# A change to a kernel

A Trainium2 kernel in Tile. Each change is traced through the code before it is run; then its result is given, and at the end why.

## The inputs

From the reference program:

~~~python
kernel_name = 'mk_gnn_ffn_d1_gnn_r8_89cf0d'
~~~

The reference program's inputs, by name, type and shape:

~~~text
x: float32 [6250, 256]
src: int32 [100000]
dst: int32 [100000]
L0_gnn_W_w: float32 [256, 256]
L0_gnn_W_b: float32 [256]
L0_gnn_a: float32 [256]
L0_ffn_W1: float32 [256, 1024]
L0_ffn_b1: float32 [1024]
L0_ffn_Wg: float32 [1024, 8]
L0_ffn_bg: float32 [8]
L0_ffn_Wd: float32 [8, 1024, 256]
L0_ffn_bd: float32 [8, 256]
~~~

## The kernel

This version passes the check below. Parts that the changes do not touch are left out, as marked.

~~~python
import struct
from contextlib import ExitStack
import concourse.bass as bass
import concourse.tile as tile
from concourse import mybir
from concourse.bass import ds
from concourse.masks import make_identity
from concourse._compat import with_exitstack
F32 = mybir.dt.float32
BF16 = mybir.dt.bfloat16
I32 = mybir.dt.int32
U16 = mybir.dt.uint16
# ... lines 13 to 20 left out
P = 128
# ... lines 22 to 43 left out
):
    nc = tc.nc
    N, C = x.shape
# ... lines 47 to 49 left out
    H = HC // D
    HID = W1.shape[1]
    NX = Wg.shape[1]
    KC = C // P
    KH = HID // P
    EPS = 1e-5
    SLOPE = 0.2
    NB = -(-N // P)
# ... lines 58 to 62 left out
    HB, HK = 2, 4
    HOT = HB * P
# ... lines 65 to 74 left out
    FB = 4
    NPH = -(-(NB - 1) // FB) + 1
    G = P // 4
# ... lines 78 to 92 left out
    waiting = dram.tile([PAIRS, P, 2, C], F32, name="waiting")
# ... lines 94 to 119 left out
    nc.vector.tensor_scalar(iota_p128, iota_p, float(P), None, op0=ALU.add)
# ... lines 121 to 129 left out
    hot_x = const.tile([P, HB, TW], F32, name="hot_x")
    hot_e = const.tile([P, HB, 2, H], F32, name="hot_e")
# ... lines 132 to 153 left out
    with ExitStack() as edges:
        edges.enter_context(tc.manual_schedule())
        plan = []
        def at(slot, place, fn, *args):
            plan.append((slot, place, len(plan), fn, args))
        kp = edges.enter_context(tc.tile_pool(name="keyp", bufs=2))
        gp = edges.enter_context(tc.tile_pool(name="gath", bufs=4))
        ep = edges.enter_context(tc.tile_pool(name="edge", bufs=2))
        fc = edges.enter_context(tc.tile_pool(name="ffnc", bufs=1))
        fw = edges.enter_context(tc.tile_pool(name="ffnw", bufs=2))
# ... lines 164 to 168 left out
        nc.vector.tensor_scalar(iota_ps, iota_r, float(P), None, op0=ALU.add)
# ... lines 170 to 262 left out
        bufs = [None] + [keyb if i % 2 == 0 else keya[:, :ES] for i in range(len(steps))]
# ... lines 264 to 403 left out
        def hot_terms():
            for g in range(HB):
# ... lines 406 to 467 left out
        def weights():
            pre.close()
            wts = edges.enter_context(tc.tile_pool(name="wts", bufs=1))
            wt["w1"] = wts.tile([P, KC, HID], F32, name="w1_sb")
            nc.sync.dma_start(out=wt["w1"], in_=W1.rearrange("(k p) f -> p k f", p=P))
            wt["b1"] = wts.tile([P, KH], F32, name="b1_sb")
            wt["wg"] = wts.tile([P, KH, G], F32, name="wg_sb")
            nc.vector.memset(wt["wg"], 0.0)
            with nc.allow_non_contiguous_dma(reason="small loads"):
                nc.sync.dma_start(out=wt["b1"], in_=b1.rearrange("(j p) -> p j", p=P))
                nc.sync.dma_start(out=wt["wg"][:, :, :NX], in_=Wg.rearrange("(j p) e -> p j e", p=P))
            wt["bg"] = wts.tile([P, NX], F32, name="bg_bc")
            nc.sync.dma_start(out=wt["bg"], in_=bg.partition_broadcast(P))
            wt["wd"] = wts.tile([P, NX * KH * C], F32, name="wd_sb")
            wt["fold"] = wts.tile([P, NX], F32, name="fold")
            nc.vector.memset(wt["fold"], 0.0)
            for g in range(4):
                nc.vector.tensor_add(wt["fold"], wt["fold"], ident[:, g * G:g * G + NX])
        def expert_weights(e):
            wdv = wt["wd"].rearrange("p (e j c) -> p e j c", e=NX, c=C)
            nc.sync.dma_start(out=wdv[:, e], in_=Wd[e].rearrange("(j p) c -> p j c", p=P))
        def expert_bias():
            wt["v"] = fw.tile([P, NX * C // P], F32, name="bd_v", bufs=1)
            nc.sync.dma_start(out=wt["v"], in_=bd.rearrange("e c -> (e c)").rearrange("(p c) -> p c", p=P))
        def bias_thirds():
            v, w = wt["v"], NX * C // P
# ... lines 494 to 501 left out
        wt = {}
        at(1, 80, weights)
        at(1, 81, expert_bias)
        at(3, 81, bias_thirds)
        at(6, 81, bias_rows)
        for e in range(NX):
            at(3 + 3 * e, 80, expert_weights, e)
        for e in range(NX + 1):
            at(26 + 12 * (NX - e), 80, lambda e=e: nc.sync.dma_start(out=by_expert[e * CAP:e * CAP + P, :], in_=empty))
        win, kept, rows, own, sums, res = {}, {}, {}, {}, {}, {}
        def window(b):
            win[b] = kp.tile([P, WIN], I32, name="win")
            seen["latest"] = "win"
            nc.gpsimd.indirect_dma_start(
                out=win[b], out_offset=None, in_=keys[:, :],
                in_offset=bass.IndirectOffsetOnAxis(ap=first[:, b:b + 1], axis=1))
        def measure(b):
            w = win[b].bitcast(F32)
            mine = kp.tile([P, WIN - HK], F32, name="mine")
            mark = 0x40000000 + ((b + 1) << 21)
            c1 = cnt[:, b:b + 1]
            c2 = kp.tile([P, 1], F32, name="c2")
            nc.vector.tensor_scalar(mine, w[:, HK:], of_bits(mark), None, op0=ALU.is_lt, op1=ALU.add, accum_out=c1)
            nc.vector.tensor_scalar(mine, w[:, HK:], of_bits(mark + (HOT << 8)), None,
                                    op0=ALU.is_lt, op1=ALU.add, accum_out=c2)
            nc.vector.tensor_scalar(c2, c2, c1, float(HK), op0=ALU.subtract, op1=ALU.min)
            nc.vector.scalar_tensor_tensor(first_f[:, b + 1:b + 2], c1, first_f[:, b:b + 1], c2,
                                           op0=ALU.add, op1=ALU.add)
            nc.vector.tensor_copy(first[:, b + 1:b + 2], first_f[:, b + 1:b + 2])
            over = kp.tile([P, 1], BF16, name="over")
            nc.vector.tensor_scalar(over, c1, float(-ND), 0.0, op0=ALU.add, op1=ALU.max)
            dsti = kp.tile([P, T], I32, name="dsti", bufs=5)
            nc.vector.tensor_scalar(dsti[:, :ND], win[b][:, HK:HK + ND], 8, 0x1FFF,
                                    op0=ALU.logical_shift_right, op1=ALU.bitwise_and)
            kept[b] = {"over": over, "dsti": dsti}
        def prefix(b):
            p_o = kept[b]["po"] = pff.tile([P, 512], F32, name="pf")[:, :3]
            over = kept[b].pop("over")
            for i, m in enumerate((before_bf, ones_bf, upto_bf)):
                nc.tensor.matmul(p_o[:, i:i + 1], m, over, start=True, stop=True)
        def prefix_out(b):
            nc.scalar.copy(late[:, b, :], kept[b].pop("po"))
            rest = kept[b]["rest"] = kp.tile([P, NR + 1], F32, name="rest")
            nc.scalar.copy(rest[:, NR:], late[:, b, 0:1])
        def split(b):
            w = win.pop(b)
            rest_i = kp.tile([P, NR], I32, name="rest_i")
            nc.vector.tensor_single_scalar(rest_i, w[:, HK + ND:], 0x1FFFFF, op=ALU.bitwise_and)
            nc.vector.tensor_scalar(kept[b]["rest"][:, :NR], rest_i, float(1 << 21), None, op0=ALU.add)
            pick = kp.tile([P, NS], F32, name="pick", bufs=1)
            nc.vector.tensor_scalar(pick, iota_s, late[:, b, 0:1], None, op0=ALU.is_ge)
            nc.vector.scalar_tensor_tensor(pick, iota_s, late[:, b, 2:3], pick, op0=ALU.is_lt, op1=ALU.mult)
            place_i = kp.tile([P, HK + ND], I32, name="place_i")
            nc.vector.tensor_single_scalar(place_i, w[:, :HK + ND], 255, op=ALU.bitwise_and)
            loc = kp.tile([P, T], F32, name="loc", bufs=5)
            nc.vector.scalar_tensor_tensor(loc[:, :ND], iota_r[:, :ND], cnt[:, b:b + 1], place_i[:, HK:],
                                           op0=ALU.is_lt, op1=ALU.mult)
            hot_i = kp.tile([P, HK], I32, name="hot_i")
            nc.vector.tensor_single_scalar(hot_i, w[:, :HK], 8, op=ALU.logical_shift_right)
            pair = kp.tile([P, HK], F32, name="pair")
            nc.vector.tensor_scalar(pair, hot_i, float(0x400000 + (b << 13)), None, op0=ALU.subtract)
            kept[b].update(loc=loc, pick=pick, pair=pair, place=place_i)
        def pick_pairs(b):
            pair, place_i = kept[b].pop("pair"), kept[b].pop("place")
            d, p = kept[b]["both"] = [kp.tile([P, HK, w], BF16, name=n, bufs=1) for n, w in (("dests", HOT), ("places", P))]
            for r in range(HK):
                nc.vector.tensor_scalar(d[:, r, :], iota_bf, pair[:, r:r + 1], None, op0=ALU.is_equal)
            nc.vector.tensor_tensor(p, iota_bf[:, P:2 * P].unsqueeze(1).to_broadcast([P, HK, P]),
                                    place_i[:, :HK].unsqueeze(2).to_broadcast([P, HK, P]), op=ALU.is_equal)
        def count_pairs(b):
            d, p = kept[b].pop("both")
            pc = kept[b]["pc"] = kept[b]["ps"][:, 256:256 + HOT].rearrange("p (g s) -> p g s", g=HB)
            for g in range(HB):
                for r in range(HK):
                    nc.tensor.matmul(pc[:, g, :], d[:, r, g * P:(g + 1) * P], p[:, r, :],
                                     start=(r == 0), stop=(r == HK - 1))
        def load_terms(b):
            tm = kept[b]["tm"] = ep.tile([P, 2, H, P], F32, name="tm", bufs=1)
            nc.sync.dma_start(out=tm.rearrange("p a h s -> p (a h s)"),
                              in_=terms[b * 2 * H:(b + 1) * 2 * H, :].rearrange("r s -> (r s)").partition_broadcast(P))
# ... lines 582 to 588 stand in the diff
                                         scale=hot_e[:, g, i, h:h + 1])
        def weigh_pairs(b):
            kept[b].pop("tm")
            wt = kept[b]["wt"]
            v = [wt[:, i].rearrange("p g h s -> p (g h s)") for i in range(2)]
            nc.vector.tensor_max(v[0], v[0], v[1])
            nc.vector.tensor_mul(wt[:, 0], wt[:, 0], kept[b].pop("pc").unsqueeze(2).to_broadcast([P, HB, H, P]))
        def add_pairs(b):
            wt = kept[b].pop("wt")
            for g in range(HB):
                for h in range(H):
                    hs = slice(h * (D + 1), (h + 1) * (D + 1))
                    nc.tensor.matmul(sums[b][:, hs], wt[:, 0, g, h, :], hot_x[:, g, hs], start=False, stop=False)
        def judge():
            nc.vector.tensor_scalar(cnt, cnt, float(WIN - HK - 1), None, op0=ALU.is_gt, op1=ALU.max,
                                    accum_out=bad[:, 0:1])
            nc.vector.tensor_scalar(cnt, late[:, :, 1], float(NS), None, op0=ALU.is_gt, op1=ALU.max,
                                    accum_out=bad[:, 1:2])
            nc.vector.tensor_scalar(den_all, den_all, TINY, None, op0=ALU.is_le, op1=ALU.max,
                                    accum_out=bad[:, 3:4])
            p_bad = pff.tile([P, 512], F32, name="pf")[:1, :4]
            nc.tensor.matmul(p_bad, ones, bad, start=True, stop=True)
            odd_f = fc.tile([1, 1], F32, name="odd_f")
            nc.vector.tensor_reduce(odd_f, p_bad, AX.X, ALU.max)
            nc.vector.tensor_tensor(odd_f, odd_f, over, op=ALU.max)
            nc.vector.tensor_scalar(odd, odd_f, 0.0, None, op0=ALU.is_gt)
        def gather_late(b):
            k = kept[b]
            k["pm"] = ps2.tile([P, 512], F32, name="pm")
            pk = k["pm"][:, :NC * (NR + 1)].rearrange("p (c r) -> p c r", c=NC)
            for c in range(NC):
                nc.tensor.matmul(pk[:, c, :], k["pick"][:, c * P:(c + 1) * P], k["rest"], start=True, stop=True)
        def choose(b):
            k = kept[b]
            loc, dsti = k["loc"], k["dsti"]
            pk = k["pm"][:, :NC * (NR + 1)].rearrange("p (c r) -> p c r", c=NC)
            col = kp.tile([P, NC], F32, name="col")
            nc.vector.tensor_sub(col, slot_of, pk[:, :, NR])
            hit = kp.tile([P, NC, NR], F32, name="hit")
            nc.vector.tensor_tensor(hit, iota_s[:, :NR].unsqueeze(1).to_broadcast([P, NC, NR]),
                                    col.unsqueeze(2).to_broadcast([P, NC, NR]), op=ALU.is_equal)
            nc.vector.tensor_mul(hit, hit, pk[:, :, :NR])
            got = kp.tile([P, NC], F32, name="got")
            nc.vector.tensor_reduce(got, hit, AX.X, ALU.add)
            got_i = kp.tile([P, NC], I32, name="got_i")
            nc.vector.tensor_copy(got_i, got)
            nc.vector.tensor_scalar(dsti[:, ND:], got_i, 8, 0x1FFF, op0=ALU.logical_shift_right, op1=ALU.bitwise_and)
            nc.vector.tensor_single_scalar(got_i, got_i, 255, op=ALU.bitwise_and)
            nc.vector.tensor_copy(loc[:, ND:], got_i)
        def spread(b):
            k = kept[b]
            pl = k.pop("pm")[:T, 512 - P:]
            nc.tensor.transpose(pl, k["loc"], ident)
            lT = kp.tile([T, P], BF16, name="lT")
            nc.scalar.copy(lT, pl)
            lrow = dram4.tile([T, P], BF16, name="lrow")
            nc.sync.dma_start(out=lrow, in_=lT)
            k["lbc"] = kp.tile([P, T * P], BF16, name="lbc", bufs=1)
            nc.sync.dma_start(out=k["lbc"], in_=lrow.rearrange("t p -> (t p)").partition_broadcast(P))
        def compare(b):
            lbc = kept[b]["lbc"]
            nc.vector.tensor_scalar(lbc, lbc, iota_p128, None, op0=ALU.is_equal)
        def factors(b):
            k = kept[b]
            k["ps"] = ps2.tile([P, 512], F32, name="pm")
            p_s = k["ps"][:, :T * 2 * H * 3].rearrange("p (t c) -> p t c", t=T)
            lbc = k.pop("lbc")
            for t in range(T):
                nc.tensor.matmul(p_s[:, t], lbc[:, t * P:(t + 1) * P],
                                 src_term[:, b].rearrange("p a i -> p (a i)"), start=True, stop=True)
        def factor_sums(b):
            k = kept[b]
            k["fs"] = ep.tile([P, T, 2 * H], F32, name="fs")
            p_s = k["ps"][:, :T * 2 * H * 3].rearrange("p (t a i) -> p t a i", t=T, i=3)
            nc.vector.tensor_reduce(k["fs"], p_s, AX.X, ALU.add)
        def fetch(b, q):
            wg = gp.tile([P, HT, TW], F32, name="wg")
            seen["latest"] = "wg"
            for t in range(QS[q], QS[q + 1]):
                nc.gpsimd.indirect_dma_start(
                    out=wg[:, t - QS[q], :], out_offset=None, in_=table[:, :],
                    in_offset=bass.IndirectOffsetOnAxis(ap=kept[b]["dsti"][:, t:t + 1], axis=0))
            rows[b, q] = [wg]
        def owned(b):
            r = rows_of(b)
            own[b] = ep.tile([P, C], F32, name="own", bufs=1)
# ... lines 675 to 678 left out
        def compare_back(b, q):
            hot = ep.tile([P, HT, P], F32, name="hot", bufs=3)
            n = QS[q + 1] - QS[q]
            nc.vector.tensor_tensor(hot[:, :n], iota_ps.unsqueeze(1).to_broadcast([P, n, P]),
                                    kept[b]["loc"][:, QS[q]:QS[q + 1]].unsqueeze(2).to_broadcast([P, n, P]),
                                    op=ALU.is_equal)
            rows[b, q].append(hot)
        def weigh(b, q):
# ... lines 687 to 691 left out
            fe = ep.tile([P, HT, 2, H], F32, name="fe")[:, :n]
            wgv = wg.rearrange("p t (a c) -> p t a c", a=2)
            nc.vector.tensor_mul(fe, kept[b]["fs"][:, ts, :].rearrange("p t (a h) -> p t a h", a=2), wgv[:, :, :, D:])
# ... lines 695 to 704 left out
        def finish(b):
            kept.pop(b)
# ... lines 707 to 718 left out
            den = ep.tile([P, H], F32, name="den")
# ... lines 720 to 725 left out
            st = ep.tile([P, 6], F32, name="st2")
# ... lines 727 to 767 left out
        def hidden(xT, n, js):
            w = n * P
            for j in js:
                ph = pff.tile([P, 512], F32, name="pf")
                for k in range(KC):
                    nc.tensor.matmul(ph[:, :w], wt["w1"][:, k, j * P:(j + 1) * P], xT[:, k, :w],
                                     start=(k == 0), stop=(k == KC - 1))
                nc.scalar.activation(hT[:, j, :w], ph[:, :w], AF.Gelu, bias=wt["b1"][:, j:j + 1])
# ... lines 776 to 797 left out
        def g_logits(k):
            w = len(blocks_of(k)) * P
            plg = res[k]["plg"] = pff.tile([P, 512], F32, name="pf")
            for j in range(KH):
                g = j % 4
                nc.tensor.matmul(plg[g * G:(g + 1) * G, :w], wt["wg"][:, j, :], hT[:, j, :w],
# ... lines 804 to 808 left out
        def g_fold(k):
            lgT = res[k].pop("lgT")
            pl = res[k]["pl"] = pff.tile([P, 512], F32, name="pf")
            for n, _ in enumerate(blocks_of(k)):
                nc.tensor.matmul(pl[:, n * NX:(n + 1) * NX], lgT[:, n * P:(n + 1) * P], wt["fold"], start=True, stop=True)
        def g_bias(k):
            n = len(blocks_of(k))
            res[k]["lg"] = fw.tile([P, FB, NX], F32, name="lg")
            nc.vector.tensor_add(res[k]["lg"][:, :n],
                                 res[k].pop("pl")[:, :n * NX].rearrange("p (b e) -> p b e", e=NX),
                                 wt["bg"].unsqueeze(1).to_broadcast([P, n, NX]))
# ... lines 820 to 861 left out
            at = fw.tile([P, FB + 1, NX], F32, name="at")
# ... lines 863 to 881 left out
        def g_rows(k, i):
            row = res[k]["row", i] = room(k == NPH - 1 and i > 1)
# ... lines 884 to 925 left out
            nc.vector.tensor_mul(spare, spare, past[:, :, NX])
            nc.vector.tensor_add(tab_f[:, 1, :], tab_f[:, 1, :], spare)
            nc.vector.tensor_scalar(tab_f[:, 0, :], tab_f[:, 0, :], float(NX - 1), None, op0=ALU.min)
            who = res[k]["who"] = fw.tile([1, NMAX, 2], I32, name="who")
            nc.vector.tensor_scalar(who[:, :n, 0], tab_f[:1, 0, :], float(KH * C), None, op0=ALU.mult)
            nc.vector.tensor_scalar(who[:, :n, 1], tab_f[:1, 0, :], float(C), None, op0=ALU.mult)
            where = res[k]["where"] = fw.tile([P, NMAX], I32, name="where")
            if not last:
                nc.vector.tensor_scalar(where[:, :n], tab_f[:, 1, :], float(P), None, op0=ALU.mult)
                yield
                return
            nc.vector.tensor_mul(pickd, which, count.unsqueeze(1).to_broadcast([P, n, NX]))
            end = tab_f[:, 0, :]
            nc.vector.tensor_reduce(end, pickd, AX.X, ALU.add)
            nc.vector.scalar_tensor_tensor(end, past[:, :, NX], float(SPARE + P), end, op0=ALU.mult, op1=ALU.add)
            base = tab_f[:, 1, :]
            nc.vector.tensor_scalar(base, base, float(P), None, op0=ALU.mult)
            nc.vector.scalar_tensor_tensor(end, end, float(-P), base, op0=ALU.add, op1=ALU.min)
            nc.vector.tensor_copy(where[:, :n], end)
            again = res[k]["again"] = spare
            nc.vector.tensor_sub(again, base, end)
            nc.vector.tensor_scalar(again, again, iota_p, float(N), op0=ALU.is_gt, op1=ALU.mult)
            yield
        def w_load(k, i):
            sr = res[k]["sr", i] = room(k == NPH - 1 or k == NPH - 2 and i in (2, 3))
            _, ro = nc.values_load_multi_w_load_instructions(
                res[k]["where"][0:1, i:i + 1], engines=[SP], min_val=0, max_val=SPARE,
                skip_runtime_bounds_check_because="a tile of a list, or the spare tile")
            nc.sync.dma_start(out=sr, in_=by_expert[ds(ro[0], P), :])
        def w_turn(k, i):
            sr = res[k]["sr", i]
            for h in range(2):
                half = res[k]["half", i, h] = fw.tile([P, 4, P], F32, name="half", bufs=3)
                turn_half(half.rearrange("p j t -> p (j t)"), lambda j: sr[:, j * P:(j + 1) * P], h)
        def w_expert(k, i):
            who = res[k]["who"]
            reason = "an expert's number, at most NX - 1"
            _, wo = nc.values_load_multi_w_load_instructions(
                who[0:1, i, 0:1], engines=[PE], min_val=0, max_val=(NX - 1) * KH * C,
                skip_runtime_bounds_check_because=reason)
            _, bo = nc.values_load_multi_w_load_instructions(
                who[0:1, i, 1:2], engines=[PE], min_val=0, max_val=(NX - 1) * C,
                skip_runtime_bounds_check_because=reason)
            py = res[k]["py", i] = pff.tile([P, 512], F32, name="pf")
            nc.tensor.matmul(py[:, :C], ones_bf[:3, :], bd3[:, ds(bo[0], C)], start=True, stop=False)
            for j in range(KH):
                nc.tensor.matmul(py[:, :C], res[k]["half", i, j // 4][:, j % 4, :],
                                 wt["wd"][:, ds(wo[0] + j * C, C)], start=False, stop=(j == KH - 1))
            for h in range(2):
                res[k].pop(("half", i, h))
        def w_out(k, i):
            sr = res[k].pop(("sr", i))
            idx = res[k]["idx", i] = (put_off_idx[:, len(put_off):len(put_off) + 1] if k < NPH - 2 else
                                      fw.tile([P, 1], I32, name="idx"))
            if "again" in res[k]:
                nc.vector.tensor_add(idx, sr[:, HID + C + 1:], res[k]["again"][:, i:i + 1])
            else:
                nc.vector.tensor_copy(idx, sr[:, HID + C + 1:])
            y = res[k]["y", i] = fw.tile([P, C], F32, name="y", bufs=2)
            nc.vector.scalar_tensor_tensor(y, res[k].pop(("py", i))[:, :C], sr[:, HID + C:HID + C + 1],
                                           sr[:, HID:HID + C], op0=ALU.mult, op1=ALU.add)
        def w_wait(k, i):
            j = len(put_off)
            put_off.append(res[k].pop(("idx", i)))
            nc.sync.dma_start(out=waiting[j // 2, :, j % 2, :], in_=res[k].pop(("y", i)))
        def late_load(j):
            n = min(2, len(put_off) - 2 * j)
            late_y[j] = ep.tile([P, HT, P], F32, name="hot", bufs=3).rearrange("p t c -> p (t c)")[:, :n * C]
            nc.sync.dma_start(out=late_y[j].rearrange("p (n c) -> p n c", c=C), in_=waiting[j, :, :n, :])
        def late_send(j):
            y = late_y.pop(j)
            for i in range(y.shape[-1] // C):
                apart("out")
                st = nc.gpsimd.indirect_dma_start(
                    out=out[:, :], out_offset=bass.IndirectOffsetOnAxis(ap=put_off[2 * j + i], axis=0),
                    in_=y[:, i * C:(i + 1) * C], in_offset=None, bounds_check=N - 1, oob_is_err=False)
                distinct(st.ins, "out")
        def w_send(k, i):
            apart("out")
            st = nc.gpsimd.indirect_dma_start(
# ... lines 1006 to 1031 stand in the diff
                at(u + q, 30, fetch, b, q)
# ... lines 1033 to 1039 stand in the diff
            bs = blocks_of(k)
            v = u[k]
            last = k == NPH - 1
            at(v, 34 if last else 51, g_norm, k)
            for i in range(-(-len(bs) // 2)):
                at(v + 0.5 * i, 52, g_xn, k, i)
                at(v + 1, 38 + 0.1 * i, g_turn, k, i)
                at(v + 1, 45 + 0.1 * i, g_turned, k, i)
            for q in range(4):
                at(v + 2 + q, 20, g_hidden, k, q)
            at(v + 6, 19, g_logits, k)
            at(v + 6, 56, g_logits_out, k)
            at(v + 7, 36, g_fold, k)
            at(v + 8, 12, g_bias, k)
            at(v + 8, 35 if last else 51, g_max, k)
            at(v + 8, 58, g_exp, k)
            at(v + 9, 35 if last else 51, g_choose, k)
            at(v + 10, 36, g_count, k)
            at(v + 11, 35 if last else 51, g_place, k)
            for i in range(len(bs)):
                t, p = (((v + 6, 40), (v + 6, 41), (v + 8, 60), (v + 8, 61))[i] if last else
                        ((v + 10, 38), (v + 11, 38), (v + 13, 38), (v + 13, 39))[i])
                at(t, p, g_rows, k, i)
                at(max(t, v + 10), p, g_rest, k, i)
                at(v + 14 if i > 1 and not last else v + 12, 44, g_send, k, i)
            rows_in = min(N, (bs[-1] + 1) * P)
            n = (TILES if last else max(0, (rows_in - LAG) // P)) - worked
            worked += n
            if n == 0:
                continue
            assert n <= NMAX
            n_off += n if k < NPH - 2 else 0
            todo = tabulate(k, n, last)
            for i in range(2):
                at(*((v + 12, 35) if last else (v + 12 + 3 * i, 53)), next, todo)
            for i in range(n):
                t = v + 15 + i if last else u[k + 1] + (5 + 8 * i // n if k < NPH - 2 else (10, 11, 12, 13, 14)[i])
# ... lines 1077 to 1083 stand in the diff
            t = 3 * NB + 3 + j + (7 if j > 9 else 0)
            at(t - 2, 66, late_load, j)
            at(t, 44.5, late_send, j)
        for _, _, _, fn, args in sorted(plan):
            fn(*args)
@with_exitstack
def gat_then_ffn_kernel(
    ctx: ExitStack,
    tc: tile.TileContext,
    x: bass.AP,
    src: bass.AP,
    dst: bass.AP,
    W: bass.AP,
    Wb: bass.AP,
    a: bass.AP,
    W1: bass.AP,
    b1: bass.AP,
    Wg: bass.AP,
    bg: bass.AP,
    Wd: bass.AP,
    bd: bass.AP,
    out: bass.AP,
):
    keep = ctx.enter_context(tc.tile_pool(name="keep", bufs=1))
    odd = keep.tile([1, 1], I32, name="odd")
    common_path(tc, x, src, dst, W, Wb, a, W1, b1, Wg, bg, Wd, bd, out, odd)
    flag = tc.nc.values_load(odd[0:1, 0:1], min_val=0, max_val=1,
                             skip_runtime_bounds_check_because="a flag, 0 or 1")
    with tc.If(flag > 0):
        general_path(tc, x, src, dst, W, Wb, a, W1, b1, Wg, bg, Wd, bd, out)
@with_exitstack
def general_path(
    ctx: ExitStack,
    tc: tile.TileContext,
    x: bass.AP,
    src: bass.AP,
    dst: bass.AP,
    W: bass.AP,
    Wb: bass.AP,
    a: bass.AP,
    W1: bass.AP,
    b1: bass.AP,
    Wg: bass.AP,
    bg: bass.AP,
    Wd: bass.AP,
    bd: bass.AP,
    out: bass.AP,
):
    nc = tc.nc
    N, C = x.shape
    E = src.shape[0]
    HC = W.shape[1]
    D = a.shape[0] // 2
    H = HC // D
    HID = W1.shape[1]
    NX = Wg.shape[1]
    KC = C // P
    KH = HID // P
    EPS = 1e-5
    SLOPE = 0.2
    NB = -(-N // P)
    NBP = NB + 1
    EC = -(-E // P)
    G = 4
    NT = -(-((EC * P + NBP * (P - 1)) // P) // G) * G
    DA = D + 1
    TW = H * DA + H
    AW = H * DA
    SW = 2 * H
    NBLK = 4
    cuts = [EC * i // NBLK for i in range(NBLK + 1)]
    const = ctx.enter_context(tc.tile_pool(name="g_const", bufs=1))
    dram = ctx.enter_context(tc.tile_pool(name="g_scratch", bufs=1, space=DRAM))
    table = dram.tile([N, TW], F32, name="table")
    slots = dram.tile([P * NT, 2], I32, name="slots")
    ident = const.tile([P, P], F32, name="ident")
    make_identity(nc, ident)
    iota_r = const.tile([P, P], F32, name="iota_r")
    nc.gpsimd.iota(iota_r, pattern=[[1, P]], base=0, channel_multiplier=0,
                   allow_small_or_imprecise_dtypes=True)
# ... lines 1164 to 1218 left out
        before = sp.tile([P, P], F32, name="before")
        nc.vector.tensor_scalar(before, iota_r, iota_p, None, op0=ALU.is_gt)
# ... lines 1221 to 1245 left out
        nc.tensor.matmul(p_pre, before, row, start=True, stop=True)
# ... lines 1247 to 1272 left out
        slot = sp.tile([P, EC], F32, name="slot")
# ... lines 1274 to 1340 left out
    wts = ctx.enter_context(tc.tile_pool(name="g_wts", bufs=1))
# ... lines 1342 to 1355 left out
    with ExitStack() as edges:
        gp = edges.enter_context(tc.tile_pool(name="g_gath", bufs=3))
        ep = edges.enter_context(tc.tile_pool(name="g_edge", bufs=2))
# ... lines 1359 to 1362 left out
        def scores(t0):
# ... lines 1364 to 1375 left out
            hotT = ep.tile([P, G, P], F32, name="hotT")
            nc.vector.tensor_scalar(hotT, p_src, iota_p, None, op0=ALU.is_equal)
            pen = ep.tile([P, G, P], F32, name="pen")
            nc.scalar.activation(pen, hotT, AF.Identity, bias=nbig, scale=BIG)
            tm_in = ep.tile([P, G, H, P], F32, name="tm_in")
            nc.vector.tensor_add(tm_in, p_t, pen.unsqueeze(2).to_broadcast([P, G, H, P]))
            tm = ep.tile([P, G, H], F32, name="tm")
# ... lines 1383 to 1386 left out
            mo = ep.tile([P, G, SW], F32, name="mo")
# ... lines 1388 to 1391 left out
            lo = ep.tile([P, G, H], F32, name="lo")
            nc.vector.tensor_add(lo, mo[:, :, :H], s_n)
            leaky(lo, lo)
            sm = ep.tile([P, G, SW], F32, name="sm")
            nc.vector.tensor_copy(sm[:, :, :H], s_n)
            mn = ep.tile([P, G, H], F32, name="mn")
# ... lines 1398 to 1401 left out
            keep = ep.tile([P, G, H], F32, name="keep", bufs=3)
# ... lines 1403 to 1407 left out
        def weigh(t0, wg, blk_of, keep, p_sm):
            z = ep.tile([P, G, H], F32, name="z")
# ... lines 1410 to 1413 left out
            ex = ep.tile([P, G, H], F32, name="ex")
            nc.scalar.activation(ex, z, AF.Exp)
            parts = []
            for g in range(G):
                hot = ep.tile([P, H, P], F32, name="hot", bufs=4)
# ... lines 1419 to 1461 left out
    with ExitStack() as ffn:
        fc = ffn.enter_context(tc.tile_pool(name="g_ffnc", bufs=1))
        fw = ffn.enter_context(tc.tile_pool(name="g_ffnw", bufs=2))
# ... lines 1465 to 1536 left out
                    py = q2.tile([P, 2, C], F32, name="py")
# ... lines 1538 to 1567 left out
~~~

## The check

Each version is built for the chip and then run in the instruction-level simulator with its race detector on. The run must end, and the outputs must be finite and agree with the reference within bounds. A version can fail by a data race, a semaphore race, a deadlock, NaN or inf, wrong values, a read of memory that it has not written, or a refusal by the build. The simulator fills memory that was never written with NaN and refuses most reads of bytes that still belong to an earlier tile. Tile gives a tile its slot at its first write; tiles of one tag take their slots in the order in which the code first writes them, while other ready work may be reordered; a deadlock over slots is found when the kernel is built.

## Change 1, to the kernel above

~~~diff
--- before.py
+++ after.py
@@ -582,7 +582,7 @@
         def scale_terms(b, g):
             tm = kept[b]["tm"]
             if g == 0:
-                kept[b]["wt"] = ep.tile([P, 2, HB, H, P], F32, name="wt", bufs=1)
+                kept[b]["wt"] = ep.tile([P, 2, HB, H, P], F32, name="wt", bufs=2)
             for i in range(2):
                 for h in range(H):
                     nc.scalar.activation(kept[b]["wt"][:, i, g, h, :], tm[:, i, h, :], AF.Identity,
@@ -1006,26 +1006,28 @@
                 out=out[:, :], out_offset=bass.IndirectOffsetOnAxis(ap=res[k].pop(("idx", i)), axis=0),
                 in_=res[k].pop(("y", i)), in_offset=None, bounds_check=N - 1, oob_is_err=False)
             distinct(st.ins, "out")
+        def ahead(b, far, near, ramp=4.0):
+            return 3 * b - near - (far - near) * min(1.0, b / ramp)
         for b in range(NB):
             u = 3 * b
-            at(u - 6, 46, window, b)
-            at(u - 4, 24, measure, b)
-            at(u - 4, 43, prefix, b)
-            at(u - 3, 5, prefix_out, b)
-            at(u - 3, 12, split, b)
-            at(u - 3, 40, gather_late, b)
+            at(ahead(b, 11, 6, 5.0), 46, window, b)
+            at(ahead(b, 9, 4), 24, measure, b)
+            at(ahead(b, 8, 4), 43, prefix, b)
+            at(ahead(b, 7, 3), 5, prefix_out, b)
+            at(ahead(b, 6, 3), 12, split, b)
+            at(ahead(b, 5, 3), 40, gather_late, b)
             at(u - 2, 17, pick_pairs, b)
-            at(u, 63, load_terms, b)
-            at(u + 1, 56, scale_terms, b, 0)
-            at(u + 2, 56, scale_terms, b, 1)
-            at(u, 43, count_pairs, b)
-            at(u + 3, 13, weigh_pairs, b)
+            at(ahead(b, 4, 2), 16, choose, b)
+            at(ahead(b, 3, 2), 33.5, spread, b)
+            at(ahead(b, 1, 0), 9, compare, b)
+            at(u, 33, factors, b)
+            at(u, 34, count_pairs, b)
+            at(u + 1, 47, factor_sums, b)
+            at(max(u - 1, -0.2), 63, load_terms, b)
+            at(u, 56, scale_terms, b, 0)
+            at(u + 1, 56, scale_terms, b, 1)
+            at(u + 2, 51, weigh_pairs, b)
             at(u + 4, 31, add_pairs, b)
-            at(u - 2, 16, choose, b)
-            at(u - 2, 40, spread, b)
-            at(u, 9, compare, b)
-            at(u, 42, factors, b)
-            at(u + 1, 10, factor_sums, b)
             at(u + 3, 62, owned, b)
             at(u + 5, 13, owned_biased, b)
             for q in range(3):
@@ -1033,7 +1035,7 @@
                 at(u + q + 1, 48, compare_back, b, q)
                 at(u + q + 1, 50, weigh, b, q)
                 at(u + q + 2, 32, add_up, b, q)
-            at(u + 5, 14, finish, b)
+            at(u + 5, 50.5 if b < NB - 1 else 14, finish, b)
         worked = n_off = 0
         u = [3 * blocks_of(k)[-1] + 5 for k in range(NPH)]
         for k in range(NPH):
@@ -1077,7 +1079,7 @@
                 at(t - 1 if last else t - 2 if k == NPH - 2 else max(t - 3, v + 15), 46 if last else 64, w_load, k, i)
                 at(t, 21, w_turn, k, i)
                 at(t + 1, 22, w_expert, k, i)
-                at(t + 2, 11 if k < NPH - 2 else 36, w_out, k, i)
+                at(t + 2, 30 if k < NPH - 2 else 36, w_out, k, i)
                 at(t + 2, 45, w_send if k >= NPH - 2 else w_wait, k, i)
         at(v + 18, 47, judge)
         for j in range(-(-n_off // 2)):
~~~

### Trace

**Step 1. The diff in order.**
- `scale_terms`: tag `wt` in `ep` goes from 1 to 2 slots.
- `ahead(b, far, near, ramp)`: a new slot function giving 3b-near at b=0 and 3b-far once b reaches the ramp.
- `window` to `gather_late`, `choose`, `spread`, `compare`: moved earlier. Tags `win`, `over`, `rest`, `pick`, `pair`, `place_i`, `dsti`, `loc`, `lT`, `lbc`; PSUM tags `pf`, `pm`.
- `factors`, `count_pairs`, `factor_sums`, `load_terms`, `scale_terms`, `weigh_pairs`: moved. Tags `pm`, `fs`, `tm`, `wt`, `dests`, `places`.
- `finish`: place 14 becomes 50.5, except for the last block.
- `w_out`: place 11 becomes 30 for k < NPH-2. Tags `pf`, `y`, and the `room` rows.

**Step 2. Running `ahead`.** Slots for b = 0, 1, 2, 3, 4, 5:
- window(46): -6, -4, -2, 0, 2, 4, then 3b-11.
- measure(24): -4, -2.25, -0.5, 1.25, 3, 6.
- prefix(43): -4, -2, 0, 2, 4, 7.
- prefix_out(5): -3, -1, 1, 3, 5, 8.
- split(12): -3, -0.75, 1.5, 3.75, 6, 9.
- gather_late(40): -3, -0.5, 2, 4.5, 7, 10.
- choose(16): -2, 0.5, 3, 5.5, 8, 11.
- spread(33.5): -2, 0.75, 3.5, 6.25, 9, 12.
- compare(9): 0, 2.75, 5.5, 8.25, 11, 14.

Within each block the producer order holds; for b=1 it is -4, -2.25, -2, -1, -0.75, -0.5, 0.5, 0.75, 2.75, then `factors` at 3.

**Step 3. Does `window(b)` read `first[:, b]` before `measure(b-1)` writes it?** The writer is `nc.vector.tensor_copy(first[:, b + 1:b + 2], ...)`. The pairs measure/window are (-4,24)/(-4,46), -2.25/-2, -0.5/0, 1.25/2, 3/4, 6/7. The write is always traced first, so a tracked dependency exists.

**Step 4. `win`, two slots.** `window(b+2)` has `split(b)` traced before it: -3 before -2, -0.75 before 0, 1.5 before 2, 3.75 before 4, 6 before 7, 9 before 10. No slot wait points forward, even at the tight pair 3.75/4.

**Step 5. Other key tags.**
- `pick`, one slot: gather_late(b) before split(b+1): -3/-0.75, -0.5/1.5, 2/3.75, 4.5/6, 7/9.
- `place_i` and `pair`, two slots: pick_pairs(b) at (3b-2,17) before split(b+2): -2/1.5, 1/3.75, 4/6, 7/9.
- `rest` and `over`: each consumer comes well before the second following allocation.
- `dsti`, five slots: last `fetch(b,2)` at 3b+2, `measure(b+5)` at 3b+6; for b=0, 2 and 6.
- `loc`, five slots: `compare_back(b,2)` at 3b+3, `split(b+5)` at 3b+9.

**Step 6. `lbc`, one slot.** The last reader is `factors(b)` at (3b,33). The next write is `spread(b+1)`: (0.75,33.5), (3.5,33.5), (6.25,33.5), and from block 4 on exactly (3b,33.5). In steady state 33 precedes 33.5, so the DMA waits for matmuls already issued. `compare(b+1)` comes nearly two slots later. The half place closes it.

**Step 7. `pm` in PSUM.** The slot count of `ps2` is left out. Lifetimes, in order of first write:
- pm0: -3 to -2.
- pm1: (-0.5,40) to (0.75,33.5).
- ps0: (0,33) to (2,51).
- pm2: (2,40) to (3.5,33.5).
- ps1: (3,33) to (5,51).
- pm3: (4.5,40) to (6.25,33.5).
- ps2 of block 2: (6,33) to (8,51).
- pm4: (7,40) to (9,33.5).

At most two of these are alive, and each third of them begins after the tile two before it ends: ps1 at 3 after ps0 at (2,51). The old order also overlapped two: gather_late(b+1) at (u,40) lived past factors(b) at (u,42). The passing code therefore has at least two slots.

**Step 8. Accumulation bits inside `ps`.** `factors` issues single start/stop matmuls, then `count_pairs` accumulates over r in columns 256 and up. The Trainium skill states that a first matmul clears bits, not data, and matmuls complete in program order. No factor matmul reopens the bank during a pair group, and `factor_sums` at (3b+1,47) still finds its columns. `weigh(b,0)` at (3b+1,50) reads `fs` after 47.

**Step 9. Pair terms.** `tm`, one slot: load (3b-1,63), last read (3b+1,56), next load (3b+2,63). For b=0 the load is at -0.2 and the read at (0,56). `wt`: first write (3b,56), last read `add_pairs` at (3b+4,31); the next at (3b+3,56) overlaps, so two slots are required and `bufs=2` gives them; the third starts at 3b+6. With one slot this would have locked. `dests`/`places`: from (3b-2,17) to (3b,34), next at (3b+1,17). The writers of `terms` and `hot_e` are left out. The extra buffer is 2·HB·H·P·4 = 2048·H bytes per partition; the total cannot be formed.

**Step 10. `w_out` at 30.** `py` from (t+1,22) now lives to (t+2,30). How many `pf` tiles are alive? In the old order, with v = u[k+1], `plg` (v+6,19 to 56), `py` (v+6,22 to v+7,11) and the prefix tile (v+6,43 to v+7,5) could be alive together. Now prefix falls at slots ≡ 1 mod 3: v+8,43 to v+9,5 beside a `py` to (v+9,30). `pl` runs (v+7,36) to (v+8,12). Of these, at most two are alive at once, no more than before. `w_wait` at 45 still follows 30, so `put_off` indices stay in order.

**Step 11. `finish` at 50.5.** Consumers: `g_norm` at (v,51) with v = 3·bs[-1]+5, and 50.5 < 51; the last block stays at 14 before 34. `own`, one slot: next write (3b+6,62). `kept.pop(b)` comes after every use. What of `sums`? `add_up(b+1,0)` stands at (3b+5,32), between the old place 14 and the new 50.5. If `finish` reads `sums[b]` from a one-slot tag, its successor's first write waits on a read traced later: a possible deadlock. Both the allocation and the body of `finish` are left out; no printed line gives one slot.

**Step 12. Weighing.** Every tag tabulated in steps 4 to 9 keeps its last reader ahead of the reuse; the tightest are `lbc` (33 before 33.5) and `wt`, closed by `bufs=2`. The riskiest new access is the late read in `finish`, ordered before `g_norm` by 50.5 < 51 but resting on an unseen slot count for `sums`. The forecast is a pass, with deadlock as the main alternative and lack of space behind it.

Verdict before the run: it passes the check (chance of passing: 73 in 100).

### Result

The version passed the check. It also gave the right result on a Trainium2 chip.

## Why change 1 passed

A near version deadlocked:

~~~text
DeadlockException: Deadlock detected!
Tile win_1438 (needed by I-1441, InstDMACopy from kernel.py::515) is waiting for a slot of tag 'win' (without tag= or offset=, a tile's tag is its name) of pool 'keyp' (bufs=2); all of that tag's slots are held by win_1243, win_1307.
If the tiles on a line above must be live at the same time, raise bufs= for their tag or give some of them another tag.
  line 1565, in kernel: with _tile.TileContext(nc) as tc:
~~~

From that version to this one:

~~~diff
--- before.py
+++ after.py
@@ -1007,9 +1007,9 @@
                 in_=res[k].pop(("y", i)), in_offset=None, bounds_check=N - 1, oob_is_err=False)
             distinct(st.ins, "out")
-        def ahead(b, far, near):
-            return 3 * b - near - (far - near) * min(1.0, b / 4.0)
+        def ahead(b, far, near, ramp=4.0):
+            return 3 * b - near - (far - near) * min(1.0, b / ramp)
         for b in range(NB):
             u = 3 * b
-            at(ahead(b, 11, 6), 46, window, b)
+            at(ahead(b, 11, 6, 5.0), 46, window, b)
             at(ahead(b, 9, 4), 24, measure, b)
             at(ahead(b, 8, 4), 43, prefix, b)
@@ -1024,5 +1024,5 @@
             at(u, 34, count_pairs, b)
             at(u + 1, 47, factor_sums, b)
-            at(u - 1, 63, load_terms, b)
+            at(max(u - 1, -0.2), 63, load_terms, b)
             at(u, 56, scale_terms, b, 0)
             at(u + 1, 56, scale_terms, b, 1)
~~~

The place that decides is the two-slot tag `win`. `window(b+2)` can take a slot only once `split(b)`, the last reader of `win[b]`, has finished. The line `at(ahead(b, 11, 6, 5.0), 46, window, b)` puts windows 2 to 5 at -2, 0, 2 and 4, after `split` 0 to 3 at -3, -0.75, 1.5 and 3.75.

The near version ramped `window` over 4.0 blocks: windows 0 to 4 stood at -6, -4.25, -2.5, -0.75 and 1. `window(4)` at 1 precedes `split(2)` at 1.5, so windows 2 and 3 hold both slots. These are likely `win_1243` and `win_1307`, with `win_1438` the fifth; the message names the tag and `bufs=2`, not the blocks.

The slower ramp also mends a second order. In the near version `window(1)` at -4.25 came before `measure(0)` at -4, which writes `first[:, 1:2]`; windows 2 to 4 likewise preceded measures 1 to 3. What that alone would give is not run. Now `window(1)` ties `measure(0)` at -4, and place 46 follows 24.

The other differing line, `max(u - 1, -0.2)`, moves only the first `load_terms`; the writer of `terms` is left out.

The trace in hindsight. The forecast was right. Steps 3 and 4 decided it: they recount the `measure`/`window` and `split`/`window` pairs, the orders that the near version breaks, and flag 3.75/4 as tight. Steps 9 and 11 left doubts on unprinted lines: space for the second `wt` buffer, the writers of `terms` and `hot_e`, and whether `sums` has one slot while `finish` waits until 50.5. The pass settles that the space suffices and that no such deadlock arises. Step 10's count of `pf` tiles also rests on an unprinted slot count; the build found no cycle there.

To carry over. When a software-pipelined schedule is ramped ahead, tabulate the first blocks of each stage inside the ramp: the last reader of block b should come before the first write of block b+`bufs`, or at least not stand behind work that waits for that write's instruction, and each loop-carried value must be written before the next block's read.
